# A change to a kernel

A Trainium2 kernel in raw Bass. Each change is traced through the code before it is run; then its result is given, and at the end why.

## The inputs

The reference program's inputs, by name, type and shape:

~~~text
L0_attn_x: float32 [16, 256, 128]
L0_attn_in_proj_w: float32 [512, 128]
L0_attn_conv_w: float32 [256, 1, 4]
L0_attn_conv_b: float32 [256]
L0_attn_x_proj_w: float32 [96, 256]
L0_attn_dt_proj_w: float32 [256, 64]
L0_attn_dt_proj_b: float32 [256]
L0_attn_A_log: float32 [256, 16]
L0_attn_D: float32 [256]
L0_attn_out_proj_w: float32 [128, 256]
L0_ffn_gate_w: float32 [8, 128]
L0_ffn_w1: float32 [8, 128, 512]
L0_ffn_b1: float32 [8, 512]
L0_ffn_w2: float32 [8, 512, 128]
L0_ffn_b2: float32 [8, 128]
L1_attn_w_qkv: float32 [384, 128]
L1_attn_b_qkv: float32 [384]
L1_attn_w_out: float32 [128, 128]
L1_attn_b_out: float32 [128]
L1_ffn_wqkv: float32 [2, 128, 1536]
L1_ffn_q_scale: float32 [2, 64]
L1_ffn_k_scale: float32 [2, 64]
L1_ffn_wo: float32 [2, 512, 128]
L1_ffn_ln_g: float32 [2, 128]
L1_ffn_ln_b: float32 [2, 128]
L1_ffn_w1: float32 [2, 128, 682]
L1_ffn_b1: float32 [2, 682]
L1_ffn_w2: float32 [2, 341, 128]
L1_ffn_b2: float32 [2, 128]
~~~

## The kernel

This version passes the check below. Parts that the changes do not touch are left out, as marked.

~~~python
import numpy as np
import concourse.bass as bass
from concourse import mybir
from contextlib import ExitStack
F32, BF16, I32, U32 = mybir.dt.float32, mybir.dt.bfloat16, mybir.dt.int32, mybir.dt.uint32
ALU = mybir.AluOpType
ACT = mybir.ActivationFunctionType
AX = mybir.AxisListType
P = 128
SEQS, L, DM = 16, 256, 128
NPAIR = SEQS // 2
T = 2 * L
TT = T // P
DI, NS, DC, DR = 256, 16, 4, 64
CH = DI // P
NG = 2
NQ = NS // NG
STEPS = NQ * CH
NE, DFF = 8, 512
FJ = DFF // P
NT = NPAIR * TT
NJ = NT + NE - 1
EW = DFF + FJ * DM + FJ
GH, GD = 16, 8
HB = 4
BLOCKS = 2 * HB
LAY, LH, LD, WIN = 2, 8, 64, 64
# ... lines 28 to 32 left out
SH = 4
H2 = LD // 2
# ... lines 35 to 177 stand in the diff
        for m in range(L_BANKS.get(unit[0], 0)):
            table[unit, m] = n % 2
            n += 1
    return table
# ... lines 182 to 189 stand in the diff
    table = {}
    slot, sq = [(0, 0), (0, 0)], (0, 0)
    for unit in order(plan, "ACT"):
        u, n, b, k = unit
        if u == "pt":
            table[unit] = slot[k % 2]
            slot[k % 2] = (b, LH * n + k + 1)
        if u == "qkv" and k % 3 < 2:
            table["sq", unit] = sq
            sq = (b, 2 * (2 * n + k // 3) + k % 3 + 1)
    rb = [(0, 0), (0, 0)]
    for unit in order(plan, "DVE"):
# ... lines 202 to 209 left out
    def up(self, by=1):
        self.n += by
        return by
def build(nc, d, out):
    ctx = ExitStack()
    with ctx:
        def sb(name, shape, dt=F32):
            return ctx.enter_context(nc.sbuf_tensor(name, shape, dt))
        def sem(name):
            return ctx.enter_context(nc.semaphore(name))
# ... lines 220 to 223 left out
        g_bank = [ctx.enter_context(nc.psum_tensor(f"g_ps{i}", [P, 512], F32))[:] for i in range(2)]
# ... lines 225 to 227 left out
        o_bank = ctx.enter_context(nc.psum_tensor("o_ps", [P, 512], F32))[:]
# ... lines 229 to 231 left out
        def tiles(bank):
            return bank.rearrange("p (t d) -> p t d", t=TT)
# ... lines 234 to 258 left out
        b_gqkv = load("g_b_qkv", [P, 3 * DM])
# ... lines 260 to 286 left out
        x1 = [sb(f"x1_{k}", [P, TT, DM])[:] for k in range(2)]
        xn = sb("xn", [P, TT, DM])[:]
        xnT = sb("xnT", [P, T])[:]
# ... lines 290 to 298 left out
        gqkv = sb("gqkv", [P, TT, 3 * DM])[:]
# ... lines 300 to 309 left out
        goT, ho = avS, go
        hT1 = sb("hT1", [P, 2, L])[:]
        rb = sb("rb", [P, 2, LH, LD])[:]
        sq = sb("sq", [P, LH, LD])[:]
        yg = sq.rearrange("p h e -> p (h e)").rearrange("p (t f) -> p t f", t=TT)
        lss = sb("lss", [P, TT, 2 * LH])[:]
        PT = [sb(f"PT{k}", [P, 3, P])[:] for k in range(2)]
# ... lines 317 to 322 left out
            def get(self, *dims, dt=F32, parts=P):
                n = int(np.prod(dims))
                words = n if dt in (F32, I32, U32) else (n + 1) // 2
                ap = arena[0:parts, self.at:self.at + words]
                self.at += words
                if dt != F32:
                    ap = ap.bitcast(dt)
                names = "abcd"[:len(dims)]
                if len(dims) > 1:
                    ap = ap.rearrange(f"p ({' '.join(names)}) -> p {' '.join(names)}",
                                      **{k: n_ for k, n_ in zip(names, dims)})
                return ap
# ... lines 335 to 342 left out
        oT, oo, hid, ga, hn, h2T = [], [], [], [], [], []
# ... lines 344 to 393 left out
        v_own, a_own = sem("v_own"), sem("a_own")
# ... lines 395 to 401 left out
        p_in, v_conv, a_xs, a_zs, p_xp, a_dbl = sem("p_in"), sem("v_conv"), sem("a_xs"), sem("a_zs"), sem("p_xp"), sem("a_dbl")
        p_dt, v_spa, a_sp, v_du = sem("p_dt"), sem("v_spa"), sem("a_sp"), sem("v_du")
        a_dA, v_bx, v_scan, v_hc, p_ys = sem("a_dA"), sem("v_bx"), sem("v_scan"), sem("v_hc"), sem("p_ys")
        v_yo, p_mo, v_mo = sem("v_yo"), sem("p_mo"), sem("v_mo")
        d_yg, v_fst, a_frs, v_xn, p_xT, v_xT = sem("d_yg"), sem("v_fst"), sem("a_frs"), sem("v_xn"), sem("p_xT"), sem("v_xT")
        p_gq, v_gq, a_gsq, v_gss, a_gr, v_gh, p_gh, a_gh = (sem("p_gq"), sem("v_gq"), sem("a_gsq"), sem("v_gss"), sem("a_gr"),
                                                         sem("v_gh"), sem("p_gh"), sem("a_gh"))
        p_gs, v_gs, a_ln, g_sub, a_at, v_vt, p_av, a_av = (sem("p_gs"), sem("v_gs"), sem("a_ln"), sem("g_sub"), sem("a_at"), sem("v_vt"),
                                                        sem("p_av"), sem("a_av"))
        p_avT, v_go, p_goT, a_goT, p_go, v_ho = sem("p_avT"), sem("v_go"), sem("p_goT"), sem("a_goT"), sem("p_go"), sem("v_ho")
# ... lines 412 to 424 left out
        table = [None]
# ... lines 426 to 438 left out
        plan = schedule()
        ring = l_rings(order(plan, "PE"))
        g_ring = g_rings(order(plan, "PE"))
        before = shared_before(plan)
# ... lines 443 to 489 left out
        def tensor_program():
            for u, i, b, k in order(plan, "PE"):
# ... lines 492 to 568 left out
                elif u == "m_sum":
# ... lines 570 to 572 left out
                    t.wait_ge(v_hc, STEPS * i + k + 1)
# ... lines 574 to 577 left out
                elif u == "m_out":
# ... lines 579 to 581 left out
                        for c in range(CH):
                            e = t.matmul(m_bank[0][:, tt * P:(tt + 1) * P], xs[:, c, tt * P:(tt + 1) * P], w_mo[:, c], start=c == 0, stop=c == 1)
# ... lines 584 to 590 stand in the diff
                        e = transpose(g_bank[z][:, tt * P:(tt + 1) * P], xn[:, tt])
# ... lines 592 to 604 stand in the diff
                        e = transpose(g_bank[z][:, hb * P:(hb + 1) * P], gpad[:, hb])
                    e.then_inc(p_gh, 1)
                    done_with[G0 + z] = (a_gh, m + 1)
                elif u == "g_score":
                    m, hb = BLOCKS * i + HB * b + k // 2, k // 2
# ... lines 610 to 620 left out
                elif u == "g_av":
# ... lines 622 to 627 left out
                    for kt in range(2):
                        for hi in range(HB):
                            e = t.matmul(av_bank[32 * hi:32 * hi + 32, (k % 2) * L:(k % 2 + 1) * L], vt[m % 2][:, kt, hi],
                                         la[m % 2][:, hi, kt * L:(kt + 1) * L], start=kt == 0, stop=kt == 1)
# ... lines 632 to 638 stand in the diff
                        for hb in range(2):
                            e = transpose(g_bank[z][:, (2 * st + hb) * P:(2 * st + hb + 1) * P],
                                          avS[:, hb * L + st * P:hb * L + (st + 1) * P])
# ... lines 642 to 648 stand in the diff
                        e = transpose(g_bank[z][:, tt * P:(tt + 1) * P], go[:, tt])
# ... lines 650 to 656 stand in the diff
                        t.matmul(g_bank[z][:, tt * P:(tt + 1) * P], ones[64:65], b_go, start=True, stop=False)
                        e = t.matmul(g_bank[z][:, tt * P:(tt + 1) * P], goT[:, tt * P:(tt + 1) * P], w_go[:], start=False, stop=True)
                    e.then_inc(p_go, 1)
                    done_with[G0 + z] = (v_ho, i + 1)
                elif u == "shift":
# ... lines 662 to 664 left out
                    else:
                        t.wait_ge(v_xn, n // LAY + 1)
# ... lines 667 to 710 left out
                elif u == "pv":
                    pt, hh = PT[k % 2], k % SH
# ... lines 713 to 769 left out
        def scalar_program():
            for u, i, b, k in order(plan, "ACT"):
# ... lines 772 to 794 left out
                elif u == "e_xt":
# ... lines 796 to 798 left out
                    a.activation(xtT[i % 2], av_bank[:, 0:P], ACT.Copy).then_inc(a_xtT, 1)
# ... lines 800 to 818 left out
                elif u == "m_xp":
                    a.wait_ge(p_xp, i + 1)
                    a.activation(dbl, m_bank[0][0:96], ACT.Copy).then_inc(a_dbl, 1)
                elif u == "m_dt":
                    use(LN_EXP)
                    a.wait_ge(v_spa, CH * i + k + 1)
# ... lines 825 to 831 stand in the diff
                        a.wait_ge(v_scan, STEPS * i + k - 1)
                    if k < CH:
# ... lines 834 to 848 left out
                elif u == "g_sq":
                    a.wait_ge(v_gq, TT * (i + 1))
                    if i:
                        a.wait_ge(p_av, BLOCKS * i)
                    a.activation(flat2(la[0])[:, 0:TT * 2 * DM].rearrange("p (t f) -> p t f", t=TT), gqkv[:, :, 0:2 * DM],
                                 ACT.Square).then_inc(a_gsq, 1)
                elif u == "g_norm":
                    use(LN_EXP)
                    a.wait_ge(v_gss, i + 1)
                    a.activation(gss, gss, ACT.Ln).then_inc(a_own, na.up())
# ... lines 859 to 865 stand in the diff
                    tt, w = divmod(k, 2)
                    a.activation((gkT if w else gqT)[:, :, tt * P:(tt + 1) * P], g_bank[z].rearrange("p (a t) -> p a t", a=HB),
                                 ACT.Copy).then_inc(a_gh, 1)
                elif u == "g_ln":
                    m = BLOCKS * i + HB * b + k
                    at, c_ = la[m % 2], cl
                    use(LN_EXP)
                    a.wait_ge(v_gs, HB * (m + 1))
# ... lines 874 to 879 left out
                elif u == "g_tan":
# ... lines 881 to 883 left out
                    a.wait_ge(g_sub, m + 1)
# ... lines 885 to 897 left out
                elif u == "g_ev":
# ... lines 899 to 902 left out
                    if m == BLOCKS // 2 * i and i:
                        a.wait_ge(p_go, i)
# ... lines 905 to 911 stand in the diff
                        a.wait_ge(p_q[b], 6 * n)
                    a.activation(hT1[0:64, b], lb()[0:64, 0:L], ACT.Copy)
                    a.activation(hT1[64:128, b, 1:L], lb()[64:128, 0:L - 1], ACT.Copy).then_inc(a_hT[b], 1)
                elif u == "qkv":
                    tt, w = divmod(k, 3)
                    a.wait_ge(p_q[b], 3 * (2 * n + tt) + w + 1)
                    if w < 2:
# ... lines 919 to 921 left out
                        a.activation(sq, lb().rearrange("p (h e) -> p h e", e=LD), ACT.Square).then_inc(a_sq[b], 1)
                    else:
                        if n:
                            a.wait_ge(p_o[b], LH * n)
                        a.activation(vv[:, 2 * b + tt], lb().rearrange("p (h e) -> p h e", e=LD), ACT.Copy).then_inc(a_v[b], 1)
# ... lines 927 to 933 left out
                elif u == "heads":
# ... lines 935 to 937 left out
                    for w, dst in ((0, qT), (1, kT)):
                        a.wait_ge(p_hd[b], 2 * (2 * n + k) + w + 1)
                        a.activation(dst[:, :, tt * P:(tt + 1) * P], lb(w).rearrange("p (a t) -> p a t", a=4), ACT.Copy).then_inc(a_qk[b], 1)
# ... lines 941 to 977 left out
        def vector_program():
            for u, i, b, k in order(plan, "DVE"):
# ... lines 980 to 985 left out
                if u == "e_ln":
                    if i == 0:
                        v.wait_ge(d_x, 16 * NPAIR)
# ... lines 989 to 995 left out
                elif u == "e_xn":
                    v.wait_ge(a_erst, i + 1)
                    for tt in range(TT * i, TT * (i + 1)):
                        e = v.tensor_scalar(xna[:, tt], xa[:, tt], e2[:, tt, 0:1], erstd[:, tt:tt + 1], ALU.subtract, ALU.mult)
# ... lines 1000 to 1005 stand in the diff
                    v.wait_ge(p_y, i + 1)
# ... lines 1007 to 1009 left out
                elif u == "m_in" and k % 2 == 0:
# ... lines 1011 to 1015 left out
                    v.tensor_scalar(o, src, conv_w[:, c, DC - 1:DC], conv_b[:, c:c + 1], ALU.mult, ALU.add).then_inc(v_own, nv.up())
# ... lines 1017 to 1024 left out
                elif u == "m_dt":
                    v.wait_ge(p_dt, CH * i + k + 1)
                    if i:
                        v.wait_ge(a_dA, STEPS * i)
                    v.tensor_scalar(dtv[:, k], m_bank[1 - k], dt_b[:, k:k + 1], None, ALU.add).then_inc(v_own, nv.up())
                    v.wait_ge(v_own, nv.n)
                    if i:
                        v.wait_ge(p_ys, STEPS * i)
                    v.scalar_tensor_tensor(tmp[:, k], dtv[:, k], -1.0, dtv[:, k], ALU.mult, ALU.min).then_inc(v_spa, 1)
                elif u == "m_du":
                    v.wait_ge(a_sp, CH * i + k + 1)
                    v.scalar_tensor_tensor(dtv[:, k], dtv[:, k], 0.0, tmp[:, k], ALU.max, ALU.add).then_inc(v_own, nv.up())
# ... lines 1037 to 1067 left out
                elif u == "m_out":
# ... lines 1069 to 1071 left out
                    v.tensor_tensor(o, o, tiles(m_bank[0]), ALU.add).then_inc(v_mo, 1)
                elif u == "f_ln":
# ... lines 1074 to 1076 left out
                    for tt in range(TT):
                        v.scalar_tensor_tensor(o[:, tt], yg[:, tt], prob[:, TT * i + tt:TT * i + tt + 1], o[:, tt],
                                               ALU.mult, ALU.add).then_inc(v_own, nv.up())
# ... lines 1080 to 1086 left out
                elif u == "f_xn":
                    o = x1[i % 2]
                    v.wait_ge(a_frs, i + 1)
                    if i:
                        v.wait_ge(p_xT, i)
                        for b_ in range(2):
                            v.wait_ge(p_sh[b_], LAY * (i - 1) + 1)
                            v.wait_ge(v_xa[b_], LAY * (i - 1) + 1)
                    for tt in range(TT):
                        e = v.tensor_scalar(xn[:, tt], o[:, tt], st2[:, tt, 0:1], rstd[:, tt:tt + 1], ALU.subtract, ALU.mult)
                    e.then_inc(v_xn, 1)
                elif u == "f_tr":
# ... lines 1099 to 1108 stand in the diff
                    v.tensor_reduce(gss, sq_.rearrange("p (k h e) -> p k h e", h=GH, e=GD), AX.X, ALU.add).then_inc(v_own, nv.up())
                    v.wait_ge(v_own, nv.n)
                    v.tensor_scalar(gss, gss, 1e-24, None, ALU.max).then_inc(v_gss, 1)
                elif u == "g_hd":
# ... lines 1113 to 1122 left out
                elif u == "g_score":
                    m, hb = BLOCKS * i + HB * b + k // 2, k // 2
                    if m:
                        v.wait_ge(g_sub, m)
                    v.wait_ge(p_gs, 2 * m + k % 2 + 1)
                    for z in range(2):
                        v.tensor_scalar(cl[:, 2 * (k % 2) + z], g_bank[z], -1.0 + 1e-7, 1.0 - 1e-7, ALU.max, ALU.min).then_inc(v_gs, 1)
                elif u == "g_av":
# ... lines 1131 to 1135 left out
                    v.tensor_reduce(n_c, la[m % 2].rearrange("p h (k s) -> p h k s", k=2), AX.X, ALU.add).then_inc(v_own, nv.up())
# ... lines 1137 to 1140 left out
                    for kt in range(2):
                        e = v.tensor_tensor(w[:, kt, :, 0:GD], gqkv[:, 2 * b + kt, 2 * DM:3 * DM].rearrange("p (h e) -> p h e", e=GD)[:, hs],
                                            bc(w[:, kt, :, GD:GD + 1], [P, HB, GD]), ALU.mult)
# ... lines 1144 to 1150 stand in the diff
                        v.wait_ge(v_out, i)
                    v.reciprocal(rr, r[:, :, :, GD + 1]).then_inc(v_own, nv.up())
# ... lines 1153 to 1163 left out
                    for st in range(2):
                        e = v.tensor_tensor(go[:, 2 * b + st, k * 64:(k + 1) * 64].rearrange("p (h e) -> p h e", e=GD),
                                            r[:, st, :, 0:GD], bc(dn[:, st].unsqueeze(2), [P, 2 * HB, GD]), ALU.mult)
# ... lines 1167 to 1173 stand in the diff
                    v.wait_ge(v_xd[1], LAY * (i + 1))
                    v.tensor_tensor(ho, ho, xd, ALU.add).then_inc(v_out, 1)
                elif u == "qkv" and k % 3 < 2:
                    tt, w = divmod(k, 3)
# ... lines 1178 to 1191 left out
                    v.tensor_reduce(lss[:, tt, w * LH:(w + 1) * LH], sq, AX.X, ALU.add).then_inc(v_sq[b], 1)
# ... lines 1193 to 1246 left out
                elif u == "lnT":
                    v.wait_ge(p_res[b], 4 * n + 3)
                    v.tensor_scalar(h2T[b], lb()[:, 0:L], ln_g[:, l:l + 1], ln_b[:, l:l + 1], ALU.mult, ALU.add).then_inc(v_h2[b], 1)
                elif u == "up":
                    mm = HC[k]
                    v.wait_ge(a_ge[b], 3 * n + k + 1)
                    v.scalar_tensor_tensor(hid[b][0:mm, k], lb()[0:mm, L:2 * L], f_b1[0:mm, l, 0, k:k + 1], ga[b][k % 2][0:mm],
                                           ALU.add, ALU.mult).then_inc(v_hid[b], 1)
                elif u == "down":
                    v.wait_ge(p_res[b], 4 * n + 4)
                    v.tensor_tensor(xd[:, two], xd[:, two], half_of(lb()), ALU.add).then_inc(v_xd[b], 1)
# ... lines 1258 to 1260 left out
        def vector_route():
# ... lines 1262 to 1264 left out
            v.wait_ge(p_elg, NPAIR)
# ... lines 1266 to 1271 left out
            v.tensor_reduce(r4[:, 1], key, AX.X, ALU.max).then_inc(v_own, nv.up())
            v.wait_ge(v_own, nv.n)
# ... lines 1274 to 1279 stand in the diff
            v.reciprocal(prob[:], r4[:, 2])
            within, total = (o_bank[:, k * NE * NT:(k + 1) * NE * NT].rearrange("p (e t) -> p e t", e=NE) for k in range(2))
            v.wait_ge(p_pre, 1)
            v.tensor_tensor_scan(flat2(upto), flat2(seg), flat2(total), 0.0, ALU.mult, ALU.add).then_inc(v_own, nv.up())
# ... lines 1284 to 1286 left out
            v.tensor_reduce(cnt[:, 0], stp, AX.X, ALU.add).then_inc(v_own, nv.up())
            v.wait_ge(v_own, nv.n)
            v.tensor_tensor_scan(cnt[:, 1], ones_row, cnt[:, 0], 0.0, ALU.mult, ALU.add).then_inc(v_own, nv.up())
            v.wait_ge(v_own, nv.n)
            v.tensor_tensor(cnt[:, 2], cnt[:, 1], cnt[:, 0], ALU.subtract).then_inc(v_own, nv.up())
            v.tensor_tensor(exj, bc(numj.unsqueeze(2), [1, NJ, NE]), bc(cnt[0:1, 1].unsqueeze(1), [1, NJ, NE]), ALU.is_ge).then_inc(v_own, nv.up())
            v.wait_ge(v_own, nv.n)
            v.tensor_reduce(exf, exj, AX.X, ALU.add).then_inc(v_own, nv.up())
# ... lines 1295 to 1299 left out
            v.tensor_tensor(upto, upto, within, ALU.add).then_inc(v_own, nv.up())
            v.wait_ge(v_own, nv.n)
            v.tensor_tensor(upto, upto, bc(cnt[:, 3].unsqueeze(2), [P, NE, NT]), ALU.add).then_inc(v_own, nv.up())
# ... lines 1303 to 1305 left out
            v.tensor_reduce(r4[:, 3], upto.rearrange("p e t -> p t e"), AX.X, ALU.add).then_inc(v_own, nv.up())
# ... lines 1307 to 1440 left out
def constants():
# ... lines 1442 to 1464 left out
    m0 = (i - np.arange(P)[None])
# ... lines 1466 to 1479 left out
~~~

## The check

Each version is built for the chip and then run in the instruction-level simulator with its race detector on. The run must end, and the outputs must be finite and agree with the reference within bounds. A version can fail by a data race, a semaphore race, a deadlock, NaN or inf, wrong values, a read of memory that it has not written, or a refusal by the build. The simulator fills memory that was never written with NaN and refuses most reads of bytes that still belong to an earlier tile. The race detector takes semaphore waits and drains, with what follows from them, as order. Queue order serves between TensorE's matmuls and transposes, except in the row-tile case below; on another engine it does not order a compute instruction's write after an earlier compute instruction's read, whatever the distance. It also counts as data races, when nothing orders them, two engines on one PSUM bank and 32-partition quadrant, reads included; two matmuls from different row tiles of one tiling mode into one bank and quadrant; and two Pool instructions in which different Q7 cores both read or both write the same 16 partitions, the cores being counted from each operand's start partition. A wait on an engine's compute instruction covers its earlier compute instructions. Most reads of SBUF or PSUM bytes last written under another tensor's name are refused, padding included.

## Change 1, to the kernel above

~~~diff
--- before.py
+++ after.py
@@ -35,143 +35,323 @@
 LN_EPS = 1e-5
 NEG = -3.0e38
 LN_EXP, SIG, GELU, SILU = "natural_log_exp_and_others", "sigmoid_and_others", "gelu_and_others", "silu_and_others"
-TAKES = {
-    "e_ln": {"DVE": 0, "ACT": 1}, "e_xn": {"DVE": 0}, "e_tr": {"PE": 0, "ACT": 1, "SP": 2}, "e_lg": {"PE": 0},
-    "e_route": {"DVE": 0, "ACT": 1}, "e_pre": {"PE": 0}, "e_scat": {"POOL": 0}, "e_load": {"SP": 0},
-    "e_xt": {"PE": 0, "ACT": 0.3}, "e_up": {"PE": 0, "ACT": 1}, "e_down": {"PE": 0, "DVE": 1}, "e_store": {"SP": 0},
-    "m_weights": {"ACT": 0, "DVE": 1}, "m_load": {"SP": 0}, "m_in": {"PE": 0, "DVE": 0.8, "ACT": 3}, "m_xp": {"PE": 0, "ACT": 1, "SP": 2},
-    "m_dt": {"PE": 0, "DVE": 0.8, "ACT": 2}, "m_du": {"DVE": 0}, "m_B": {"SP": 0}, "m_C": {"SP": 0}, "m_bx": {"ACT": -2, "DVE": 0},
-    "m_scan": {"DVE": 0}, "m_hc": {"DVE": 0}, "m_sum": {"PE": 0}, "m_fin": {"DVE": 0}, "m_out": {"PE": 0, "DVE": 1.8},
-    "x_load": {"SP": 0}, "f_yg": {"POOL": 0}, "f_ln": {"DVE": 0, "ACT": 2}, "f_xn": {"DVE": 0}, "f_tr": {"PE": 0, "DVE": 1},
-    "g_qkv": {"PE": 0, "DVE": 0.8}, "g_sq": {"ACT": 0, "DVE": 1}, "g_norm": {"ACT": 0}, "g_hd": {"DVE": 0, "PE": 0.4, "ACT": 1}, "g_score": {"PE": 0, "DVE": 1},
-    "g_ln": {"ACT": 0}, "g_sub": {"POOL": 0}, "g_tan": {"ACT": 0}, "g_pow": {"ACT": 0}, "g_av": {"DVE": 0, "PE": 4}, "g_ev": {"ACT": 0},
-    "g_avT": {"PE": 0, "DVE": 0.5}, "g_oT": {"PE": 0, "ACT": 0.6}, "g_out": {"PE": 0, "DVE": 1.2}, "out": {"DVE": 0, "SP": 1},
-    "zeros": {"DVE": 0},
-    "shift": {"PE": 0, "ACT": 1.8}, "qkv": {"PE": 0, "ACT": 1.6, "DVE": 1.8, "POOL": 4}, "norm": {"DVE": 0, "ACT": 0.2},
-    "qn": {"DVE": 0}, "heads": {"PE": 0, "ACT": 1.8}, "score": {"PE": 0, "DVE": 1.6, "ACT": 1.8}, "pt": {"PE": 0, "ACT": 1.8}, "pv": {"PE": 0},
-    "on": {"DVE": 0}, "oT": {"PE": 0, "ACT": 1.8}, "wo": {"PE": 0, "DVE": 1.6}, "ln": {"PE": 0, "DVE": 1.6, "ACT": 1.8}, "ln2": {"DVE": 0},
-    "lnT": {"PE": 0, "DVE": 1.6}, "up": {"PE": 0, "ACT": 1.6, "DVE": 1.8}, "down": {"PE": 0, "DVE": 1.6},
+STAGES = {
+    "e_ln": [("DVE", 1.7), ("ACT", 0.6)], "e_xn": [("DVE", 0.7)], "e_tr": [("PE", 0.6), ("ACT", 0.65), ("SP", 0.1)],
+    "e_lg": [("PE", 0.6)], "e_route": [("DVE", 1.0), ("ACT", 0.5)], "e_pre": [("PE", 0.4)], "e_place": [("DVE", 9.0)],
+    "e_scat": [("POOL", 40.0)], "e_load": [("SP", 0.6)], "e_xt": [("PE", 0.15), ("ACT", 0.35)], "e_up": [("PE", 1.0), ("ACT", 1.3)],
+    "e_down": [("PE", 1.3), ("DVE", 0.3)], "e_store": [("SP", 0.1)],
+    "m_weights": [("ACT", 0.4), ("DVE", 3.0)], "m_load": [("SP", 0.1)], "m_xp": [("PE", 1.9), ("ACT", 0.7), ("SP", 0.1)],
+    "m_dt": [("PE", 1.0), ("DVE", 1.4), ("ACT", 1.6)], "m_du": [("DVE", 1.3)], "m_B": [("SP", 0.1)], "m_C": [("SP", 0.1)],
+    "m_ex": [("ACT", 1.4)], "m_bx": [("DVE", 1.2)], "m_scan": [("DVE", 2.3)], "m_hc": [("DVE", 1.2)], "m_sum": [("PE", 1.8)],
+    "m_fin": [("DVE", 1.3)], "x_load": [("SP", 0.1)], "m_out": [("PE", 2.0), ("DVE", 0.7)],
+    "f_yg": [("POOL", 4.0)], "f_ln": [("DVE", 3.0), ("ACT", 0.6)], "f_xn": [("DVE", 0.7)], "f_tr": [("PE", 0.6), ("DVE", 0.7)],
+    "g_qkv": [("PE", 0.8), ("DVE", 0.6)], "g_sq": [("ACT", 1.2), ("DVE", 1.3)], "g_norm": [("ACT", 0.7)],
+    "g_hd": [("DVE", 0.3), ("PE", 0.6), ("ACT", 0.65)], "g_score": [("PE", 1.2), ("DVE", 1.4)], "g_ln": [("ACT", 4.0)],
+    "g_sub": [("POOL", 4.6)], "g_tan": [("ACT", 4.0)], "g_pow": [("ACT", 4.0)], "g_av": [("DVE", 3.2), ("PE", 2.0)],
+    "g_ev": [("ACT", 0.65)], "g_avT": [("PE", 0.6), ("DVE", 1.3)], "g_oT": [("PE", 0.6), ("ACT", 0.65)],
+    "g_out": [("PE", 1.5), ("DVE", 0.7)], "out": [("DVE", 0.7), ("SP", 0.1)], "zeros": [("DVE", 0.3)],
+    "shift": [("PE", 0.4), ("ACT", 0.7)], "norm": [("DVE", 0.15), ("ACT", 0.5)], "qn": [("DVE", 1.2)], "heads": [("PE", 1.1), ("ACT", 1.25)],
+    "score": [("PE", 1.3), ("DVE", 0.9), ("ACT", 1.4)], "pt": [("PE", 0.45), ("ACT", 0.52)], "pv": [("PE", 0.7)], "on": [("DVE", 0.9)],
+    "oT": [("PE", 0.6), ("ACT", 0.65)], "wo": [("PE", 2.0), ("DVE", 0.4)], "ln": [("PE", 0.6), ("DVE", 1.2), ("ACT", 0.5)],
+    "ln2": [("DVE", 0.6)], "lnT": [("PE", 0.35), ("DVE", 0.4)], "up": [("PE", 1.0), ("ACT", 0.5), ("DVE", 0.45)], "down": [("PE", 1.9), ("DVE", 0.4)],
 }
-LAYER = ([("shift", 0, 2.5)] + [("qkv", k, 1.2) for k in range(6)] + [("norm", 0, 1.5)]
-         + [x for k in range(2) for x in (("qn", k, 1.5), ("heads", k, 2.5))]
-         + [x for k in range(2) for x in (("score", 2 * k, 2.5), ("score", 2 * k + 1, 3.0), ("pt", 4 * k, 1.0), ("pt", 4 * k + 1, 1.5),
-                                          ("pv", 4 * k, 0.5), ("pt", 4 * k + 2, 0.5), ("pv", 4 * k + 1, 0.5), ("pt", 4 * k + 3, 1.5),
-                                          ("pv", 4 * k + 2, 1.0), ("pv", 4 * k + 3, 1.5), ("on", k, 1.0))]
-         + [("oT", 0, 1.0), ("oT", 1, 2.5), ("wo", 0, 2.5), ("ln", 0, 3.0), ("ln2", 0, 1.5), ("lnT", 0, 2.5)]
-         + [("up", k, 1.0) for k in range(3)] + [("down", 0, 3.0)])
-LENGTH = sum(x[2] for x in LAYER)
-EARLY, PERIOD, TAIL = 170.0, 235.0, 235.0
+LANDS = {"SP": 4.5, "POOL": 2.0}
+NEEDS = {"e_ln": "ln", "e_route": "ln", "m_weights": "ln", "m_dt": "ln", "m_ex": "ln", "f_ln": "ln", "g_norm": "ln", "g_ln": "ln", "g_pow": "ln",
+         "norm": "ln", "score": "ln", "ln": "ln", "m_in": "silu", "g_tan": "tan", "up": "gelu"}
+SWITCH = 10.0
+L_BANKS = {"shift": 1, "qkv": 1, "heads": 2, "score": 2, "pt": 1, "oT": 1, "wo": 1, "ln": 1, "lnT": 1, "up": 1, "down": 1}
+G_BANKS = {"f_tr": 1, "g_qkv": 1, "g_hd": 1, "g_score": 2, "g_avT": 1, "g_oT": 1, "g_out": 1}
+LAYER = ("shift qkv0 qkv1 qkv2 qkv3 qkv4 qkv5 norm qn0 heads0 qn1 heads1 score0 score1 pt0 pt1 pv0 pt2 pv1 pt3 pv2 pv3 on0 score2 score3 "
+         "pt4 pt5 pv4 pt6 pv5 pt7 pv6 pv7 on1 oT0 oT1 wo ln ln2 lnT up0 up1 up2 down")
+LAYER = [(x.rstrip("0123456789"), int(x[-1])) if x[-1].isdigit() and x != "ln2" else (x, 0) for x in LAYER.split()]
+def stages(unit):
+    u, n, b, k = unit
+    if u == "m_in":
+        return [("PE", 0.95), ("ACT", 0.7)] if k % 2 else [("PE", 0.95), ("DVE", 2.6), ("ACT", 0.8)]
+    if u == "qkv":
+        return [[("PE", 0.95), ("ACT", 0.65), ("DVE", 2.1)], [("PE", 0.95), ("ACT", 0.65), ("DVE", 2.1), ("POOL", 2.6)],
+                [("PE", 0.95), ("ACT", 0.65)]][k % 3]
+    return STAGES[u]
+def all_units():
+    want, after = {}, {}
+    def unit(time, what, *comes_after):
+        what = what + (0,) * (4 - len(what))
+        want[what] = time
+        after[what] = [x + (0,) * (4 - len(x)) for x in comes_after]
+    for n in range(NPAIR):
+        unit(n, ("e_ln", n))
+        unit(n + 0.1, ("e_xn", n), ("e_ln", n))
+        unit(n + 0.2, ("e_tr", n), ("e_xn", n))
+        unit(n + 0.3, ("e_lg", n), ("e_tr", n))
+    unit(9, ("e_route",), *[("e_lg", n) for n in range(NPAIR)])
+    unit(9.1, ("e_pre",), ("e_route",))
+    unit(9.2, ("e_place",), ("e_pre",), ("e_route",))
+    unit(9.3, ("e_scat",), ("e_place",))
+    for j in range(NJ):
+        t0 = 50 + 2.7 * j
+        unit(t0, ("e_load", j), ("e_scat",), *[(u, j - 3) for u in ("e_down", "e_xt") if j >= 3])
+        unit(t0, ("e_xt", j), ("e_load", j))
+        unit(t0, ("e_up", j), ("e_xt", j), *[("e_down", j - 2) for z in range(1) if j >= 2])
+        unit(t0, ("e_down", j), ("e_up", j), *[("e_store", j - 2) for z in range(1) if j >= 2])
+        unit(t0, ("e_store", j), ("e_down", j))
+    unit(12, ("m_weights",), ("e_place",))
+    for n in range(NPAIR):
+        t0 = 12 if n == 0 else FIRST + PERIOD * (n - 1)
+        step = 4.5 if n == 0 else (PERIOD - 30) / STEPS
+        unit(t0, ("m_load", n), ("e_tr", 0 if n == 0 else NPAIR - 1), *[("m_sum", n - 1, 0, STEPS - 1 - c) for c in range(CH) if n])
+        for k in range(4):
+            unit(t0 + k, ("m_in", n, 0, k), ("m_load", n), ("m_weights",), *[("m_out", n - 1) for z in range(1) if n])
+        unit(t0 + 8, ("m_xp", n), *[("m_in", n, 0, k) for k in range(4)])
+        for c in range(CH):
+            unit(t0 + 12 + c, ("m_dt", n, 0, c), ("m_xp", n))
+            unit(t0 + 14 + c, ("m_du", n, 0, c), ("m_dt", n, 0, c))
+        t1 = t0 + 18
+        for q in range(NQ):
+            last = CH * (q - 1) - 1
+            unit(t0 + 10 + q, ("m_B", n, 0, q), ("m_xp", n), *[("m_bx", n, 0, last) for z in range(1) if q >= 2])
+            unit(t0 + 10 + q, ("m_C", n, 0, q), ("m_xp", n), *[("m_hc", n, 0, last) for z in range(1) if q >= 2])
+        for k in range(STEPS):
+            q, c = divmod(k, CH)
+            t2 = t1 + step * k
+            unit(t2 - 4, ("m_ex", n, 0, k), ("m_du", n, 0, c), *[("m_scan", n, 0, k - 2) for z in range(1) if k >= 2])
+            unit(t2, ("m_bx", n, 0, k), ("m_du", n, 0, 0), ("m_du", n, 0, 1), ("m_B", n, 0, q), *[("m_sum", n, 0, k - 2) for z in range(1) if k >= 2])
+            unit(t2, ("m_scan", n, 0, k), ("m_bx", n, 0, k), ("m_ex", n, 0, k))
+            unit(t2, ("m_hc", n, 0, k), ("m_scan", n, 0, k), ("m_C", n, 0, q))
+            unit(t2, ("m_sum", n, 0, k), ("m_hc", n, 0, k), *[("m_sum", n, 0, k - 1) for z in range(1) if k])
+        t3 = t1 + step * STEPS
+        unit(t3 - 10, ("x_load", n), ("m_xp", n), *[("g_out", n - 2) for z in range(1) if n >= 2])
+        for c in range(CH):
+            unit(t3, ("m_fin", n, 0, c), ("m_sum", n, 0, STEPS - 2 + c))
+        unit(t3, ("m_out", n), ("m_fin", n, 0, 0), ("m_fin", n, 0, 1), ("x_load", n))
+    for i in range(NPAIR):
+        start = EARLY + PERIOD * i
+        unit(start - 30, ("f_yg", i), ("e_store", NJ - 1), ("e_store", NJ - 2),
+             *[("qkv", LAY * i - 1, b, k) for b in range(2) for k in (3, 4) if i])
+        unit(start - 20, ("f_ln", i), ("f_yg", i), ("m_out", i))
+        unit(start - 20, ("f_xn", i), ("f_ln", i), *[(u, LAY * (i - 1), b) for b in range(2) for u in ("wo", "shift") if i],
+             *[("f_tr", i - 1) for z in range(1) if i])
+        unit(start - 20, ("f_tr", i), ("f_xn", i), *[("g_qkv", i - 1, 0, tt) for tt in range(TT) if i])
+        for tt in range(TT):
+            unit(start, ("g_qkv", i, 0, tt), ("f_tr", i), *[("g_av", i - 1, 1, HB - 1) for z in range(1) if i])
+        unit(start, ("g_sq", i), *[("g_qkv", i, 0, tt) for tt in range(TT)])
+        unit(start, ("g_norm", i), ("g_sq", i))
+        cycle = PERIOD / 4
+        hd, blk = None, None
+        for b in range(2):
+            for k in range(4):
+                hd_ = ("g_hd", i, b, k)
+                unit(start + 2 * cycle * b, hd_, ("g_norm", i), *([hd] if hd else []), *[("g_score", i, 0, k_) for k_ in range(2 * HB) if b])
+                hd = hd_
+            for hb in range(HB):
+                t1 = start + 2 * cycle * b + cycle * (hb // 2)
+                z = hb % 2
+                m = HB * b + hb
+                prev = [("g_sub", i, *divmod(m - 1, HB))] if m else [("g_sub", i - 1, 1, HB - 1)] if i else []
+                prev2 = [("g_av", i, *divmod(m - 2, HB))] if m >= 2 else [("g_av", i - 1, 1, HB - 2 + m)] if i else []
+                unit(t1, ("g_score", i, b, 2 * hb), *[("g_hd", i, b, k) for k in range(4)], *prev)
+                unit(t1, ("g_score", i, b, 2 * hb + 1), ("g_score", i, b, 2 * hb), *prev)
+                unit(t1, ("g_ln", i, b, hb), ("g_score", i, b, 2 * hb), ("g_score", i, b, 2 * hb + 1), *prev2)
+                unit(t1, ("g_sub", i, b, hb), ("g_ln", i, b, hb))
+                unit(t1 + 12, ("g_tan", i, b, hb), ("g_sub", i, b, hb))
+                unit(t1 + 20, ("g_pow", i, b, hb), ("g_tan", i, b, hb))
+                unit(t1 + 20, ("g_av", i, b, hb), ("g_pow", i, b, hb), *prev2, *[("g_av", i, b, hb - 1) for x in range(1) if hb],
+                     *[("g_ev", i, *divmod(m // 2 - 1, 2)) for x in range(1) if z == 0 and m], *[("g_ev", i - 1, 1, 1) for x in range(1) if m == 0 and i])
+                if z:
+                    old = [("g_avT", i, *divmod(m // 2 - 1, 2))] if m > 1 else [("g_out", i - 1)] if i else []
+                    unit(t1 + 20, ("g_ev", i, b, hb // 2), ("g_av", i, b, hb), *old)
+                    unit(t1 + 20, ("g_avT", i, b, hb // 2), ("g_ev", i, b, hb // 2), *[("out", i - 1) for x in range(1) if i])
+        unit(start + 4 * cycle, ("g_oT", i), ("g_avT", i, 1, 1))
+        unit(start + 4 * cycle, ("g_out", i), ("g_oT", i))
+        unit(start + PERIOD, ("out", i), ("g_out", i), ("down", LAY * i + 1, 0), ("down", LAY * i + 1, 1))
+        for b in range(2):
+            for l in range(LAY):
+                n = LAY * i + l
+                for j, (u, k) in enumerate(LAYER):
+                    t1 = start + PERIOD * (0.25 * b + 0.5 * l + 0.5 * j / len(LAYER))
+                    x = [("zeros", 0, b)]
+                    if u == "shift":
+                        x = [("down", n - 1, b)] if l else [("f_xn", i)] + [("qkv", n - 1, b, z) for z in range(6) if n]
+                    elif u == "qkv":
+                        x = [("shift", n, b)] + [("down", n - 1, b) for z in range(1) if n] + [("pv", n - 1, b, 7) for z in range(1) if n and k % 3 == 2]
+                    elif u == "norm":
+                        x = [("qkv", n, b, z) for z in (0, 1, 3, 4)]
+                    elif u == "qn":
+                        x = [("norm", n, b)]
+                    elif u == "heads":
+                        x = [("qn", n, b, k)]
+                    elif u == "score":
+                        x += [("heads", n, b, 0), ("heads", n, b, 1)] + [("score", n, b, k - 1) for z in range(1) if k]
+                        x += [("pt", n, b, 2 * k - 4 + z) for z in range(2) if k >= 2]
+                    elif u == "pt":
+                        x = [("score", n, b, k // 2)] + [("pt", n, b, k - 1) for z in range(1) if k]
+                    elif u == "pv":
+                        x = [("pt", n, b, k), ("qkv", n, b, 2), ("qkv", n, b, 5)] + [("pv", n, b, k - 1) for z in range(1) if k]
+                        x += [("on", n, b, 0) for z in range(1) if k == SH]
+                    elif u == "on":
+                        x = [("pv", n, b, SH * k + z) for z in range(SH)] + [("heads", n, b, z) for z in range(2)]
+                    elif u == "oT":
+                        x = [("on", n, b, 0), ("on", n, b, 1)]
+                    elif u == "wo":
+                        x = [("oT", n, b, 0), ("oT", n, b, 1)] + [("out", i - 1) for z in range(1) if i and l == 0]
+                    elif u == "ln":
+                        x = [("wo", n, b)]
+                    elif u == "ln2":
+                        x = [("ln", n, b)]
+                    elif u == "lnT":
+                        x = [("ln2", n, b)]
+                    elif u == "up":
+                        x = [("lnT", n, b)] + [("up", n, b, k - 2) for z in range(1) if k == 2]
+                    elif u == "down":
+                        x = [("up", n, b, z) for z in range(3)]
+                    unit(t1, (u, n, b, k), *x)
+    for b in range(2):
+        unit(EARLY - 1, ("zeros", 0, b), ("f_yg", 0))
+    return want, after
+EARLY, FIRST, PERIOD = 160.0, 120.0, 230.0
+def holds(unit):
+    u, n, b, k = unit
+    takes, frees = {}, {}
+    if u in L_BANKS:
+        takes[0] = ["l_ring"] * L_BANKS[u]
+        if u != "ln":
+            frees[2 if u == "qkv" and k % 3 < 2 else -1] = ["l_ring"] * L_BANKS[u]
+    if u == "ln2":
+        frees[-1] = ["l_ring"]
+    if u in G_BANKS:
+        takes[1 if u == "g_hd" else 0] = ["g_ring"] * G_BANKS[u]
+        frees[-1] = ["g_ring"] * G_BANKS[u]
+    if u == "qkv" and k % 3 < 2:
+        takes[1], takes[2] = ["sq"], [f"rb{k % 3}"]
+        frees[2] = frees[2] + ["sq"]
+        if k % 3:
+            frees[3] = ["rb0", "rb1"]
+    if u == "pt":
+        takes[1] = [f"PT{k % 2}"]
+    if u == "pv":
+        if k % SH == 0:
+            takes[0] = ["o_bank"]
+        frees[0] = [f"PT{k % 2}"]
+    if u == "on":
+        frees[-1] = ["o_bank"]
+    if u in ("e_tr", "e_up"):
+        takes[0], frees[1] = [f"g{n % 2}"], [f"g{n % 2}"]
+    if u == "e_down":
+        takes[0], frees[-1] = [f"l{n % 2}"], [f"l{n % 2}"]
+    if u == "e_xt":
+        takes[0], frees[-1] = ["av"], ["av"]
+    if u == "m_in":
+        takes[0], frees[1] = [f"m{k % 2}"], [f"m{k % 2}"]
+    if u == "m_xp":
+        takes[0], frees[1] = ["m0"], ["m0"]
+    if u == "m_dt":
+        takes[0], frees[1] = [f"m{1 - k}"], [f"m{1 - k}"]
+    if u == "m_sum" and k < CH:
+        takes[0] = [f"m{k}"]
+    if u == "m_fin":
+        frees[0] = [f"m{k}"]
+    if u == "m_out":
+        takes[0], frees[-1] = ["m0"], ["m0"]
+    return takes, frees
 def schedule():
-    plan = []
-    def at(time, *unit):
-        plan.append((time, unit + (0,) * (4 - len(unit))))
-    for n in range(NPAIR):
-        at(2 * n, "e_ln", n)
-        at(2 * n + 2.5, "e_xn", n)
-        at(2 * n + 3.5, "e_tr", n)
-        at(2 * n + 5, "e_lg", n)
-    at(22, "e_route")
-    at(24, "e_pre")
-    at(34, "e_scat")
-    for j in range(NJ):
-        t0 = 44 + 2.9 * j
-        at(t0 - 8, "e_load", j)
-        at(t0, "e_xt", j)
-        at(t0 + 1.4, "e_up", j)
-        at(t0 + 3.8, "e_down", j)
-        at(t0 + 5, "e_store", j)
-    def mamba(n, t0, step):
-        at(t0 - 4, "m_load", n)
-        for k in range(4):
-            at(t0 + 1.3 * k, "m_in", n, 0, k)
-        at(t0 + 11, "m_xp", n)
-        for c in range(CH):
-            at(t0 + 14 + 1.5 * c, "m_dt", n, 0, c)
-            at(t0 + 17 + 2 * c, "m_du", n, 0, c)
-        t1 = t0 + 22
-        for q in range(NQ):
-            free = t1 + step * CH * (q - 1)
-            at(free - 0.8 * step if q >= 2 else t0 + 13.5 + 0.2 * q, "m_B", n, 0, q)
-            at(free if q >= 2 else t0 + 13.6 + 0.2 * q, "m_C", n, 0, q)
-        for k in range(STEPS):
-            t2 = t1 + step * k
-            at(t2, "m_bx", n, 0, k)
-            at(t2 + 0.2 * step, "m_scan", n, 0, k)
-            at(t2 + 0.65 * step, "m_hc", n, 0, k)
-            at(t2 + 0.9 * step, "m_sum", n, 0, k)
-        t3 = t1 + step * STEPS + 1
-        at(t3 - 6, "x_load", n)
-        for c in range(CH):
-            at(t3 + c, "m_fin", n, 0, c)
-        at(t3 + 3, "m_out", n)
-        return t3 + 6
-    at(16, "m_weights")
-    end = mamba(0, 24, 4.9)
-    for n in range(1, NPAIR):
-        end = mamba(n, end + 2, 6.0 if n == 1 else (PERIOD - 34) / STEPS)
-    at(EARLY - 1, "zeros", 0, 0)
-    at(EARLY - 1, "zeros", 0, 1)
-    start = EARLY
-    for i in range(NPAIR):
-        period = PERIOD if i + 1 < NPAIR else TAIL
-        at(start - 6, "f_yg", i)
-        at(start - 2, "f_ln", i)
-        at(start + 1, "f_xn", i)
-        at(start + 2, "f_tr", i)
-        for b in range(2):
-            t0 = start + 4 + period * 0.2 * b
-            for l in range(LAY):
-                for u, k, takes in LAYER:
-                    at(t0, u, LAY * i + l, b, k)
-                    t0 += takes * period * 0.4 / LENGTH
-        for tt in range(TT):
-            at(start + 3 + 1.5 * tt, "g_qkv", i, 0, tt)
-        at(start + 10, "g_sq", i)
-        at(start + 13, "g_norm", i)
-        cycle = (period - 29) / 4
-        for b in range(2):
-            t0 = start + 20 + 2 * cycle * b
-            for k in range(4):
-                at(t0 - 5 + k, "g_hd", i, b, k)
-            for pair in range(2):
-                t1 = t0 + cycle * pair
-                for z in range(2):
-                    hb = 2 * pair + z
-                    at(t1 + 5 * z, "g_score", i, b, 2 * hb)
-                    at(t1 + 5 * z + 2, "g_score", i, b, 2 * hb + 1)
-                    at(t1 + 5 * z + 4, "g_ln", i, b, hb)
-                    at(t1 + 5 * z + 8, "g_sub", i, b, hb)
-                    at(t1 + 4.5 * z + 15, "g_tan", i, b, hb)
-                    at(t1 + 4.5 * z + 25, "g_pow", i, b, hb)
-                    at(t1 + 5 * z + 30, "g_av", i, b, hb)
-                at(t1 + 41, "g_ev", i, b, pair)
-                at(t1 + 42.5, "g_avT", i, b, pair)
-        end = start + 20 + 4 * cycle
-        at(end, "g_oT", i)
-        at(end + 2, "g_out", i)
-        at(start + period + 1, "out", i)
-        start += period
-    return spaced(plan)
-L_BANKS = {"shift": 1, "qkv": 1, "heads": 2, "score": 2, "pt": 1, "oT": 1, "wo": 1, "ln": 1, "lnT": 1, "up": 1, "down": 1}
-TAKEN = {"ln": 4.0}
-def spaced(plan):
-    ready, free, result = {}, [0.0, 0.0], []
-    takes = {(u, k): x for u, k, x in LAYER}
-    for time, unit in sorted(plan):
-        u, n, b, k = unit
-        if (u, k) in takes and u not in ("g_score",):
-            time = max([time, ready.get(b, 0.0)] + free[:L_BANKS.get(u, 0)])
-            ready[b] = time + takes[u, k] * 0.8
-            for z in range(L_BANKS.get(u, 0)):
-                free = free[1:] + [time + TAKEN.get(u, 2.0)]
-            free = sorted(free) if u == "ln" else free
-        if u == "out":
-            time = max(time, ready[0] + 2, ready[1] + 2)
-        result.append((time, unit))
-    return result
+    want, after = all_units()
+    left = {x: len(set(a_)) for x, a_ in after.items()}
+    next_ = {}
+    for x, a_ in after.items():
+        for y in set(a_):
+            next_.setdefault(y, []).append(x)
+    engines = {e: [] for e in ("PE", "ACT", "DVE", "POOL", "SP")}
+    free_at = {e: 0.0 for e in engines}
+    plan = {e: [] for e in engines}
+    rings = {"l_ring": [True, True], "g_ring": [True, True]}
+    turn, back = {"l_ring": 0, "g_ring": 0}, {"l_ring": [], "g_ring": []}
+    taken, held = set(), {}
+    table = "ln"
+    events = []
+    series = {}
+    for x in want:
+        for e, _ in stages(x):
+            series.setdefault((x[0], x[2] if (x[0], x[3]) in LAYER else 0, e), []).append(x)
+    def line(unit, e):
+        return series[unit[0], unit[2] if (unit[0], unit[3]) in LAYER else 0, e]
+    def offer(unit, stage, time):
+        engines[stages(unit)[stage][0]].append((unit, stage, time))
+    def may(unit, stage):
+        if line(unit, stages(unit)[stage][0])[0] != unit:
+            return False
+        names = holds(unit)[0].get(stage, [])
+        for r in rings:
+            c = names.count(r)
+            if any(not rings[r][(turn[r] + z) % 2] for z in range(c)):
+                return False
+        return not any(x in taken for x in names if x not in rings)
+    def finish(unit, stage, time):
+        frees = holds(unit)[1]
+        last = stage == len(stages(unit)) - 1
+        for x in frees.get(stage, []) + (frees.get(-1, []) if last else []):
+            if x in rings:
+                owner = unit if unit[0] != "ln2" else ("ln",) + unit[1:]
+                rings[x][held[owner, x].pop(0)] = True
+            else:
+                taken.discard(x)
+        if not last:
+            offer(unit, stage + 1, time)
+            return
+        for x in next_.get(unit, []):
+            left[x] -= 1
+            if left[x] == 0:
+                offer(x, 0, time)
+    for x in want:
+        if left[x] == 0:
+            offer(x, 0, 0.0)
+    now, done, todo = 0.0, 0, sum(len(stages(x)) for x in want)
+    while done < todo:
+        again = True
+        while again:
+            again = False
+            for e in engines:
+                if free_at[e] > now:
+                    continue
+                best = None
+                for x in engines[e]:
+                    unit, stage, _ = x
+                    if not may(unit, stage):
+                        continue
+                    needs = NEEDS.get(unit[0]) if e == "ACT" else None
+                    cost = want[unit] + (SWITCH if needs and needs != table else 0)
+                    if best is None or cost < best[0]:
+                        best = (cost, x, needs)
+                if best is None:
+                    continue
+                unit, stage, _ = x = best[1]
+                engines[e].remove(x)
+                for b_ in holds(unit)[0].get(stage, []):
+                    if b_ in rings:
+                        rings[b_][turn[b_] % 2] = False
+                        held.setdefault((unit, b_), []).append(turn[b_] % 2)
+                        turn[b_] += 1
+                    else:
+                        taken.add(b_)
+                takes = stages(unit)[stage][1]
+                if best[2] and best[2] != table:
+                    takes += 1.3 * (2 if best[2] == "tan" and table == "ln" else 1)
+                    table = best[2]
+                free_at[e] = now + takes
+                plan[e].append(unit)
+                line(unit, e).pop(0)
+                lands = LANDS.get(e, 0.0) if e == "SP" or unit[0] in ("e_scat", "f_yg") else 0.15
+                events.append((now + takes + lands, done, unit, stage))
+                done += 1
+                again = True
+        times = [x for x in free_at.values() if x > now] + [x[0] for x in events]
+        if not times:
+            raise ValueError([(e, x[:3]) for e, x in engines.items()])
+        now = min(times)
+        for x in sorted(y for y in events if y[0] <= now):
+            events.remove(x)
+            finish(x[2], x[3], x[0])
+    return plan
 def order(plan, engine):
-    mine = [(time + TAKES[unit[0]][engine], n, unit) for n, (time, unit) in enumerate(plan) if engine in TAKES[unit[0]]]
-    return [unit for _, _, unit in sorted(mine)]
+    return plan[engine]
 def l_rings(units):
     table, n = {}, 0
     for unit in units:
@@ -182,8 +362,8 @@
 def g_rings(units):
     table, n = {}, 0
     for unit in units:
-        if unit[0] in ("f_tr", "g_qkv", "g_hd", "g_avT", "g_oT", "g_out"):
-            table[unit] = n % 2
+        for m in range(G_BANKS.get(unit[0], 0)):
+            table[unit, m] = n % 2
             n += 1
     return table
 def shared_before(plan):
@@ -584,7 +764,7 @@
                     e.then_inc(p_mo, 1)
                     done_with[M0] = (v_mo, i + 1)
                 elif u == "f_tr":
-                    z = g_ring[unit]
+                    z = g_ring[unit, 0]
                     into(G0 + z)
                     t.wait_ge(v_xn, i + 1)
                     for tt in range(TT):
@@ -592,13 +772,13 @@
                     e.then_inc(p_xT, 1)
                     done_with[G0 + z] = (v_xT, i + 1)
                 elif u == "g_qkv":
-                    z = g_ring[unit]
+                    z = g_ring[unit, 0]
                     into(G0 + z)
                     t.wait_ge(v_xT, i + 1)
                     t.matmul(g_bank[z][:, 0:3 * DM], xnT[:, k * P:(k + 1) * P], w_gqkv[:], start=True, stop=True).then_inc(p_gq, 1)
                     done_with[G0 + z] = (v_gq, TT * i + k + 1)
                 elif u == "g_hd":
-                    m, z = 2 * TT * i + 4 * b + k, g_ring[unit]
+                    m, z = 2 * TT * i + 4 * b + k, g_ring[unit, 0]
                     into(G0 + z)
                     t.wait_ge(v_gh, m + 1)
                     for hb in range(HB):
@@ -632,7 +812,7 @@
                     e.then_inc(p_av, 1)
                     done_with[AV] = (a_av, m // 2 + 1)
                 elif u == "g_avT":
-                    m, z = BLOCKS // 2 * i + 2 * b + k, g_ring[unit]
+                    m, z = BLOCKS // 2 * i + 2 * b + k, g_ring[unit, 0]
                     into(G0 + z)
                     t.wait_ge(a_av, m + 1)
                     for st in range(2):
@@ -642,7 +822,7 @@
                     e.then_inc(p_avT, 1)
                     done_with[G0 + z] = (v_go, m + 1)
                 elif u == "g_oT":
-                    z = g_ring[unit]
+                    z = g_ring[unit, 0]
                     into(G0 + z)
                     t.wait_ge(v_go, BLOCKS // 2 * (i + 1))
                     for tt in range(TT):
@@ -650,7 +830,7 @@
                     e.then_inc(p_goT, 1)
                     done_with[G0 + z] = (a_goT, i + 1)
                 elif u == "g_out":
-                    z = g_ring[unit]
+                    z = g_ring[unit, 0]
                     into(G0 + z)
                     t.wait_ge(a_goT, i + 1)
                     for tt in range(TT):
@@ -825,7 +1005,7 @@
                     a.activation(tmp[:, k], tmp[:, k], ACT.Exp).then_inc(a_own, na.up())
                     a.wait_ge(a_own, na.n)
                     a.activation(tmp[:, k], tmp[:, k], ACT.Ln, bias=one_b[:, 0:1]).then_inc(a_sp, 1)
-                elif u == "m_bx":
+                elif u == "m_ex":
                     q, c = divmod(k, CH)
                     use(LN_EXP)
                     if STEPS * i + k >= 2:
@@ -859,7 +1039,7 @@
                     a.wait_ge(a_own, na.n)
                     a.activation(gss, gss, ACT.Exp, scale=-0.5).then_inc(a_gr, 1)
                 elif u == "g_hd":
-                    m, z = 2 * TT * i + 4 * b + k, g_ring[unit]
+                    m, z = 2 * TT * i + 4 * b + k, g_ring[unit, 0]
                     a.wait_ge(p_gh, m + 1)
                     if BLOCKS * i + HB * b:
                         a.wait_ge(p_gs, 2 * (BLOCKS * i + HB * b))
@@ -905,7 +1085,7 @@
                     a.activation(avS, av_bank, ACT.Copy).then_inc(a_av, 1)
                 elif u == "g_oT":
                     a.wait_ge(p_goT, i + 1)
-                    a.activation(goT, g_bank[g_ring[unit]], ACT.Copy).then_inc(a_goT, 1)
+                    a.activation(goT, g_bank[g_ring[unit, 0]], ACT.Copy).then_inc(a_goT, 1)
                 elif u == "shift":
                     a.wait_ge(p_sh[b], n + 1)
                     if n:
@@ -1000,6 +1180,8 @@
                     e.then_inc(v_exn, 1)
                 elif u == "e_route":
                     vector_route()
+                elif u == "e_place":
+                    vector_place()
                 elif u == "m_weights":
                     vector_weights()
                 elif u == "e_down":
@@ -1099,10 +1281,10 @@
                     v.wait_ge(p_xT, i + 1)
                     if i:
                         v.wait_ge(p_gq, TT * i)
-                    v.tensor_copy(xnT, g_bank[g_ring[unit]]).then_inc(v_xT, 1)
+                    v.tensor_copy(xnT, g_bank[g_ring[unit, 0]]).then_inc(v_xT, 1)
                 elif u == "g_qkv":
                     v.wait_ge(p_gq, TT * i + k + 1)
-                    v.tensor_tensor(gqkv[:, k], g_bank[g_ring[unit]][:, 0:3 * DM], b_gqkv[:], ALU.add).then_inc(v_gq, 1)
+                    v.tensor_tensor(gqkv[:, k], g_bank[g_ring[unit, 0]][:, 0:3 * DM], b_gqkv[:], ALU.add).then_inc(v_gq, 1)
                 elif u == "g_sq":
                     sq_ = flat2(la[0])[:, 0:TT * 2 * DM]
                     v.wait_ge(a_gsq, i + 1)
@@ -1144,7 +1326,7 @@
                     e.then_inc(v_vt, 1)
                 elif u == "g_avT":
                     m = BLOCKS // 2 * i + 2 * b + k
-                    r = g_bank[g_ring[unit]].rearrange("p (s h e) -> p s h e", s=2, e=32)
+                    r = g_bank[g_ring[unit, 0]].rearrange("p (s h e) -> p s h e", s=2, e=32)
                     rr, dn = gfac[:, 0], gfac[:, 1]
                     v.wait_ge(p_avT, m + 1)
                     if m == BLOCKS // 2 * i and i:
@@ -1167,7 +1349,7 @@
                     e.then_inc(v_go, 1)
                 elif u == "g_out":
                     v.wait_ge(p_go, i + 1)
-                    v.tensor_tensor(ho, tiles(g_bank[g_ring[unit]]), x1[i % 2], ALU.add).then_inc(v_ho, 1)
+                    v.tensor_tensor(ho, tiles(g_bank[g_ring[unit, 0]]), x1[i % 2], ALU.add).then_inc(v_ho, 1)
                 elif u == "out":
                     v.wait_ge(v_ho, i + 1)
                     v.wait_ge(v_xd[0], LAY * (i + 1))
@@ -1274,6 +1456,7 @@
             v.tensor_tensor(oh.rearrange("p e t -> p t e"), key, by_tile(r4[:, 1]), ALU.is_equal).then_inc(v_own, nv.up())
             v.wait_ge(v_own, nv.n)
             v.tensor_copy(oh_b, oh).then_inc(v_route, 1)
+        def vector_place():
             v.wait_ge(a_ex, 1)
             v.tensor_reduce(r4[:, 2], ex, AX.X, ALU.add).then_inc(v_own, nv.up())
             v.wait_ge(v_own, nv.n)
~~~

### Trace

1. The hunks, in order:
- `TAKES`, timed `schedule()` and `spaced` go. `STAGES`, `LANDS`, `NEEDS`, `G_BANKS`, `all_units`, `holds` and a list-scheduling `schedule()` replace them, and `order` returns `plan[engine]`. Every engine's program order changes.
- `g_rings` keys become `(unit, m)`, and `g_score` now consumes two ring turns.
- PE, ACT and DVE users of the g ring (`f_tr`, `g_qkv`, `g_hd`, `g_avT`, `g_oT`, `g_out`) index `g_ring[unit, 0]`.
- The ACT branch `m_bx` becomes `m_ex`.
- DVE gains `e_place`, and `vector_route` is split at `v.wait_ge(a_ex, 1)`.
No buffer, semaphore or shape is added.

2. Is any work dropped from an engine? `m_in` odd k has no DVE stage, and DVE handles only `u == "m_in" and k % 2 == 0`. `qkv` with k % 3 == 2 has PE and ACT only, and the DVE branch tests `k % 3 < 2`. The POOL stage remains only for k % 3 == 1; the Pool branch is left out. `m_bx` keeps DVE, and its ACT half is `m_ex`, 16 per pair (NQ = 8, CH = 2). The other printed unit and engine pairs match the old table.

3. The g ring. `g_rings` walks PE order and alternates n; `schedule` alternates `turn["g_ring"]` when a PE stage starts. `g_hd` takes its bank at stage 1, which is its PE stage, so both counts agree. `g_score` takes two turns, leaves parity unchanged, and uses both `g_bank[z]`, z = 0, 1. All printed readers use the new key. A missed old key would raise a KeyError; the left-out g-ring places cannot be checked, but none of the printed ones is missed.

4. Route and place. `e_place` comes after `e_route` and `e_pre`. DVE issues `tensor_copy(oh_b, oh).then_inc(v_route, 1)`, ACT raises `a_ex`, PE raises `p_pre`, and `vector_place` waits on both. `m_weights` depends on `e_place`, so mamba DVE work cannot enter the gap. `nv` counts in DVE program order, so a self wait still names the latest value. Whether `vector_place` needs a name local to `vector_route` depends on left-out lines; in the printed ones it defines `within` and `total` itself.

5. A plan that omits a real wait could deadlock, so the printed waits are compared with `after`. `m_ex` waits `v_scan >= 16i + k - 1`. At k = 2, i = 0 that is 1, scan 0, and the edge is `m_scan` k-2. At k = 15 it is 14, scan 13. At i = 1, k = 1 it is 16, the last scan of pair 0, implied through `m_out(0)` and `m_in(1)`. `m_dt` waits `a_dA >= 16i` and `p_ys >= 16i`, covered by the same chain.

6. Scan buffers: `m_B` q >= 2 follows `m_bx` at CH*(q-1)-1. For q = 2 that is k = 1, the last step of q = 0; for q = 7 it is k = 11, the last of q = 5. `m_C` has the same form on `m_hc`. `m_bx` k follows `m_sum` k-2. PSUM m0 and m1 are free when `m_sum` 0 and 1 start, because `m_bx` needs both `m_du`.

7. G path. ACT `g_hd` waits `p_gs >= 2*(8i + 4b)`. For b = 1 all eight first-half scores are edges; for b = 0, i > 0 the path runs through `g_norm`, `g_qkv` and `g_av(i-1, 1, 3)`. DVE `g_score` waits `g_sub >= m`, and `prev` is block m-1. `g_ln` waits `v_gs >= 4(m+1)`; four clips per block meet it. Its `la[m % 2]` is guarded in the plan by `prev2`, block m-2; for m = 0, i = 1 this is `g_av(0, 1, 2)`. `g_ev` waits `p_go >= i` on its first trip, and `old` is `g_out(i-1)`. `g_avT` waits `v_out >= i`, and `out(i-1)` is an edge. No missing edge appears here.

8. F path. `f_xn` waits `p_xT`, `p_sh` and `v_xa` at LAY*(i-1)+1; its edges are `f_tr(i-1)`, `shift` and `wo` of layer 2(i-1). `yg` aliases `sq`: `f_yg(i)` follows `qkv` 3 and 4 of layer 2i-1 for both b, and the next `sq` writers follow `shift`, `f_xn` and `f_ln`. The alias closes in the plan.

9. L path. `shift` ACT waits `p_q >= 6n`; for l = 0 the six old `qkv` are edges, for l = 1 `down` implies them. V copies wait `p_o >= 8n`, covered by `pv` 7. `up` k = 2 follows k = 0, so `ga[b][0]` is free. `ln` keeps its bank until `ln2` through the `owner` key. Single-bank and double-bank turns match `l_rings`.

10. Does `e_xt(j)` miss an edge for `xtT[j % 2]`, read by `e_up(j-2)`? The only route is `e_load(j)` after `e_down(j-3)`, with 0.6 + 4.5 of load time. A left-out ACT wait on `e_up(j-2)` would bite only if PE placed an ACT-dependent unit ahead of it. `e_xt(j+1)` needs `e_down(j-2)`, so it cannot be that unit. By then `e_up(j-2)` has normally run. Remote, not closed by an edge.

11. Can `schedule` itself stall and raise ValueError? Half 0 may hold `o_bank` after `pv0`, while half 1's `pt0` takes `PT0` on ACT; half 0's `pt2` then lacks `PT0`, and half 1's `pv0` lacks `o_bank`. That cycle needs both halves in the pt phase. For that, half 1's `score` needs both l banks, while each finished `pt` whose successor has its `score` done offers that successor in the same event at a smaller `want`. The quarter-period stagger favours one half. The `sq` and `rb0` pair is similar: half 0's `qkv` 0 to 5 are all offered together and reach ACT before half 1's. Priorities guard both cases; the edges do not.

12. Same-engine write-after-read. In `g_avT`, the reciprocal is followed by left-out steps, and the last product reads `gfac[:, 1]`. `v_own` waits inside units cover earlier DVE instructions. Left-out scratch uses cannot be checked.

13. Early bank sharing: `e_tr`, `e_up`, `e_down` and `e_xt` use G, L and AV banks outside the rings, and all end before `e_store(NJ-1)`, which gates `f_yg`. PE's `into` and `done_with` follow program order anyway, so no bank conflict follows.

14. Weighing. Every printed wait compared has an edge or a hold, and ring parities agree. The riskiest accesses are the shared `PT`/`o_bank` and `sq`/`rb` resources under free ordering; for `PT`, `sq` and `rb`, `shared_before(plan)`, rebuilt from the new orders, supplies their waits, and `holds` keeps the orders feasible. If something fails, a deadlock from an unmodelled wait or a stalled scheduler comes first. The forecast is a pass.

Verdict before the run: it passes the check (chance of passing: 66 in 100).

### Result

The version passed the check. It also gave the right result on a Trainium2 chip.

## Why change 1 passed

A near version failed with a data race:

~~~text
PsumBankConflict: PSUM bank conflict (core 0): PE WRITE(m_ps0) and the earlier DVE READ(m_ps0) both use PSUM bank 0, partitions 0-31, and nothing orders them: the earlier instruction is DVE instruction #1355 and engine PE is only synchronized with DVE instructions through #1350.
[cut]
~~~

From that version to this one:

~~~diff
--- before.py
+++ after.py
@@ -268,7 +268,15 @@
     table = "ln"
     events = []
+    series = {}
+    for x in want:
+        for e, _ in stages(x):
+            series.setdefault((x[0], x[2] if (x[0], x[3]) in LAYER else 0, e), []).append(x)
+    def line(unit, e):
+        return series[unit[0], unit[2] if (unit[0], unit[3]) in LAYER else 0, e]
     def offer(unit, stage, time):
         engines[stages(unit)[stage][0]].append((unit, stage, time))
     def may(unit, stage):
+        if line(unit, stages(unit)[stage][0])[0] != unit:
+            return False
         names = holds(unit)[0].get(stage, [])
         for r in rings:
@@ -330,4 +338,5 @@
                 free_at[e] = now + takes
                 plan[e].append(unit)
+                line(unit, e).pop(0)
                 lands = LANDS.get(e, 0.0) if e == "SP" or unit[0] in ("e_scat", "f_yg") else 0.15
                 events.append((now + takes + lands, done, unit, stage))
~~~

The waits name a unit by its index, not by its place in the plan: `v.wait_ge(p_dt, CH * i + k + 1)`, `done_with[M0] = (v_mo, i + 1)`, `v.wait_ge(p_gq, TT * i + k + 1)`. That rule comes from the code. A semaphore only counts, so each engine must emit the units of one kind in index order. The new list scheduler picks the cheapest ready unit that `may` allows, and a resource hold could let a later index go first. `line(unit, ...)[0] != unit` in `may`, with `line(unit, e).pop(0)`, keeps each series in index order on each engine, with halves separate for layer units.

The near version lacks exactly `series`, `line`, the test and the pop. Its message has PE writing `m_ps0` after DVE #1355 while PE is ordered only through #1350. The message names no units. A likely route: `m_in` k = 2 needs m0, held through the 2.6 DVE stage of k = 0, while k = 3 finds m1 free earlier and overtakes it. A wait computed from an index can then be met by another unit's increment, for instance DVE's wait for k = 2 by the increment of k = 3, so that DVE reads m0 with nothing ordering PE's write; the `m_in` waits stand in left-out lines. The old timed plan placed `m_in` at `t0 + 1.3 * k`, `m_dt` at `1.5 * c` apart and `m_fin` at `t3 + c`, in index order.

The trace in hindsight. The forecast was right, but the deciding risk was not examined: step 1 and all later steps leave out `series` and `line`. Steps 5 to 9 match counts with edges, which holds only when each series runs in index order. Step 13 argues that "PE's `into` and `done_with` follow program order anyway, so no bank conflict follows"; the near version also has a PE program order, and it has a conflict on `m_ps0`, because the counts go by index. Step 14 ranks a deadlock first; the near fault was a race. Its claim that `shared_before(plan)` "supplies their waits" rests on left-out lines, as do parts of steps 4, 10 and 12. The pass settles the stall doubt of step 11 and the `xtT` doubt of step 10 for this plan only.

To carry over. When a fixed timetable is replaced by a scheduler that reorders units, check that units whose semaphore waits are computed from their index still come out in index order on every engine, as well as that each wait has an edge.
